# A change to a kernel

A Trainium2 kernel in raw Bass. Each change is traced through the code before it is run; then its result is given, and at the end why.

## The inputs

The reference program's inputs, by name, type and shape:

~~~text
x: float32 [6250, 64]
src: int32 [200000]
dst: int32 [200000]
edge_attr_64: float32 [200000, 64]
L0_gnn_Wl: float32 [64, 64]
L0_gnn_Wr: float32 [64, 64]
L0_gnn_att: float32 [1, 4, 16]
L0_gnn_W1: float32 [64, 128]
L0_gnn_b1: float32 [64]
L0_gnn_W2: float32 [64, 64]
L0_gnn_b2: float32 [64]
L1_gnn_W1: float32 [64, 128]
L1_gnn_b1: float32 [128]
L1_gnn_W2: float32 [128, 64]
L1_gnn_b2: float32 [64]
L1_gnn_bn_gamma: float32 [64]
L1_gnn_bn_beta: float32 [64]
~~~

## The kernel

This version passes the check below. Parts that the changes do not touch are left out, as marked.

~~~python
from contextlib import ExitStack
import numpy as np
import concourse.bass as bass
from concourse import mybir
F32 = mybir.dt.float32
BF16 = mybir.dt.bfloat16
I32 = mybir.dt.int32
ALU = mybir.AluOpType
ACT = mybir.ActivationFunctionType
AX = mybir.AxisListType
P = 128
N, E, D = 6250, 200000, 64
HEADS = 4
DH = D // HEADS
SLOPE = 0.2
LN_EPS = 1e-5
BN_EPS = 1e-5
BLOCKS = -(-N // P)
LAST = N - (BLOCKS - 1) * P
EDGE_TILES = 8
EDGE_GROUP = EDGE_TILES * P
EDGE_GROUPS = -(-E // EDGE_GROUP)
FULL_EDGES = (EDGE_GROUPS - 1) * EDGE_GROUP
TAIL_PARTS = (E - FULL_EDGES) // EDGE_TILES
EDGE_COLS = EDGE_GROUPS * EDGE_TILES
FULL_COLS = EDGE_COLS - EDGE_TILES
GROUP_TILES = 4
GROUP = GROUP_TILES * P
LOG_P, LOG_ROW = 7, 12
ROW = 1 << LOG_ROW
SORT_LOG = LOG_P + LOG_ROW
NODE_BITS = 13
NODE_MASK = (1 << NODE_BITS) - 1
KEY_BIT = 1 << (2 * NODE_BITS + 1)
NO_KEY = float(np.array([KEY_BIT | ((1 << 2 * NODE_BITS) - 1)], np.int32).view(np.float32)[0])
CHUNKS = 13
CHUNK_ROWS = 32
GROUPS = 832
assert GROUPS * GROUP >= 2 * E + BLOCKS * (GROUP - 1) and GROUPS * GROUP <= 1 << SORT_LOG
TILES = GROUPS * GROUP_TILES
CHUNK_GROUPS = GROUPS // CHUNKS
CHUNK_TILES = TILES // CHUNKS
ROW_TILES = CHUNK_TILES // CHUNK_ROWS
SCAN = ROW_TILES * P
STEP_GROUPS = 2
STEP_TILES = STEP_GROUPS * GROUP_TILES
STEP = STEP_TILES * P
STEPS = GROUPS // STEP_GROUPS
CHUNK_STEPS = STEPS // CHUNKS
GATHER_SLOTS = 8
LAG = 4
PAD = GATHER_SLOTS * STEP_TILES
SORTED_STEPS = (1 << SORT_LOG) // STEP
FAR = 8192.0
BIG = 1e30
ACCW = DH + 1
SHIFT = 16384
def at_least(eng, sem, value):
    if isinstance(value, int) and value <= 0:
        return
    eng.wait_ge(sem, value)
def load_blocks(eng, tile, dram, sem):
    full = (BLOCKS - 1) * P
    eng.dma_start(tile[:, 0:BLOCKS - 1, :], dram[0:full, :].rearrange("(b p) f -> p b f", p=P)).then_inc(sem, 16)
    eng.dma_start(tile[0:LAST, BLOCKS - 1, :], dram[full:N, :]).then_inc(sem, 16)
def store_blocks(eng, dram, tile, sem):
    full = (BLOCKS - 1) * P
    eng.dma_start(dram[0:full, :].rearrange("(b p) f -> p b f", p=P), tile[:, 0:BLOCKS - 1, :]).then_inc(sem, 16)
# ... lines 69 to 79 stand in the diff
    chain.link(nc_reduce(dve, m.mean[:, :], x[:, :, :]))
    chain.link(dve.tensor_scalar(m.mean[:, :], m.mean[:, :], 1.0 / D, None, ALU.mult))
    spread = m.mean[:, :].unsqueeze(2).to_broadcast([P, BLOCKS, D])
    chain.link(dve.tensor_tensor(h[:, :, :], x[:, :, :], spread, ALU.subtract))
    chain.link(dve.tensor_tensor(square[:, :, :], h[:, :, :], h[:, :, :], ALU.mult))
    chain.link(nc_reduce(dve, m.var[:, :], square[:, :, :]))
    dve.tensor_scalar(m.var[:, :], m.var[:, :], 1.0 / D, LN_EPS, ALU.mult, ALU.add).then_inc(s_var, 1)
    dve.wait_ge(s_std, turn)
    chain.link(dve.reciprocal(m.rstd[:, :], m.rstd[:, :]))
    chain.link(dve.tensor_tensor(m.mean[:, :], m.rstd[:, :], m.rstd[:, :], ALU.mult))
    chain.link(dve.tensor_tensor(m.mean[:, :], m.mean[:, :], m.var[:, :], ALU.mult))
    chain.link(dve.tensor_scalar(m.mean[:, :], m.mean[:, :], -0.5, 1.5, ALU.mult, ALU.add))
    chain.link(dve.tensor_tensor(m.rstd[:, :], m.rstd[:, :], m.mean[:, :], ALU.mult))
    spread = m.rstd[:, :].unsqueeze(2).to_broadcast([P, BLOCKS, D])
    return dve.scalar_tensor_tensor(h[:, :, :], h[:, :, :], 0.0, spread, ALU.max, ALU.mult)
def nc_reduce(dve, out, in_, op=ALU.add):
    return dve.tensor_reduce(out, in_, AX.X, op)
def build(nc, t, out, stop=None):
    with ExitStack() as whole:
        m = Memory()
        m.nc, m.t, m.out = nc, t, out
        def sb(name, shape, dt, ctx=whole):
            return ctx.enter_context(nc.sbuf_tensor(name, shape, dt))
        def sem(name):
            return whole.enter_context(nc.semaphore(name))
        m.sb, m.sem = sb, sem
        m.bank = [whole.enter_context(nc.psum_tensor(f"bank{i}", [P, 512], F32)) for i in range(8)]
        m.gr_table = nc.dram_tensor("gr_table", (N, D), F32).ap()
        m.h2_table = nc.dram_tensor("h2_table", (N, D), F32).ap()
        m.gl_table = nc.dram_tensor("gl_table", (BLOCKS, P, D), F32).ap()
        m.gr_rows = nc.dram_tensor("gr_rows", (STEPS, P, STEP_TILES * D), F32).ap()
        m.place_rows = nc.dram_tensor("place_rows", (SORTED_STEPS, STEP), BF16).ap()
        m.pen_rows = nc.dram_tensor("pen_rows", (SORTED_STEPS, SCAN), BF16).ap()
        m.h = sb("h_sb", [P, BLOCKS, D], F32)
        m.src = sb("src_sb", [P, EDGE_COLS], I32)
        m.dst = sb("dst_sb", [P, EDGE_COLS], I32)
        m.ident = sb("ident", [P, P], F32)
        m.ident_bf = sb("ident_bf", [P, P], BF16)
        m.ones = sb("ones", [P, P], F32)
        m.iota_row = sb("iota_row", [P, P], F32)
        m.iota_node = sb("iota_node", [P, BLOCKS], F32)
        m.att = sb("att_sb", [P, D], F32)
        m.w1t_out = sb("w1t_out", [D, D], F32)
        m.w1t_h = sb("w1t_h", [D, D], F32)
        m.b1_l0 = sb("b1_l0", [D, 1], F32)
        m.w2t = sb("w2t", [D, D], F32)
        m.b2_l0 = sb("b2_l0", [P, D], F32)
        m.w1_l1 = sb("w1_l1", [D, 2 * D], F32)
        m.b1_l1 = sb("b1_l1", [2 * D, 1], F32)
        m.w2_l1 = sb("w2_l1", [2 * D, D], F32)
        m.cols_l1 = sb("cols_l1", [D, 3], F32)
        m.mean = sb("mean", [P, BLOCKS], F32)
        m.var = sb("var", [P, BLOCKS], F32)
# ... lines 133 to 175 left out
    nc, t, sb, sem, bank = m.nc, m.t, m.sb, m.sem, m.bank
# ... lines 177 to 411 left out
def sort(m, ctx):
    nc, sb, sem, bank = m.nc, m.sb, m.sem, m.bank
    bits = sb("bits", [P, LOG_P], I32, ctx)
    sign = sb("sign", [P, LOG_P + 1], F32, ctx)
    turn = sb("turn", [P, LOG_P + 1], F32, ctx)
# ... lines 417 to 421 left out
    turns = 2 * LOG_P
# ... lines 423 to 426 left out
    with nc.Block() as block:
# ... lines 428 to 431 left out
        def _(dve):
# ... lines 433 to 456 left out
            c.link(dve.tensor_copy(turn[:, 0:1], sign[:, 0:1]))
            c.link(dve.tensor_tensor(turn[:, 1:LOG_P + 1], sign[:, 1:LOG_P + 1], sign[:, 0:LOG_P], ALU.mult))
# ... lines 459 to 462 left out
            c.link(dve.tensor_scalar(m.keys[at][:, :], m.keys[at][:, :], turn[:, 0:1], None, ALU.mult))
            within = [1 << i for i in reversed(range(LOG_ROW))]
            for stage in range(LOG_ROW, SORT_LOG + 1):
# ... lines 466 to 488 left out
                else:
                    passes(within[1:-split], at, 0, ROW)
                    at = (at + LOG_ROW - 1 - split) % 2
                    for half in range(2):
                        passes(within[-split:], at, half * HALF, HALF)
                        done = m.keys[(at + split) % 2][:, half * HALF:(half + 1) * HALF]
                        c.link(dve.tensor_scalar(done, done, turn[:, which + 1:which + 2], None, ALU.mult))
# ... lines 496 to 501 left out
        def _(pe):
            for n in range(turns):
# ... lines 504 to 512 left out
        def _(act):
            for n in range(turns):
# ... lines 515 to 518 left out
def decode(m, ctx, final):
    nc, sb, sem, bank = m.nc, m.sb, m.sem, m.bank
# ... lines 521 to 526 left out
    before = sb("before", [P, 1], F32, ctx)
# ... lines 528 to 539 left out
    with nc.Block() as block:
        @block.sync
        def _(sp):
            sp.wait_ge(s_seg, 1)
            sp.dma_start(before[1:P, :], seg[0:P - 1, ROW - 1:ROW]).then_inc(s_before, 16)
# ... lines 545 to 563 left out
        def _(dve):
            c = Chain(dve, s_chain)
            key = keys[:, :].bitcast(I32)
            c.link(dve.memset(before[:, :], -1.0))
# ... lines 568 to 577 left out
            c.link(dve.tensor_tensor(pad_f[:, 0:1], seg[:, 0:1], before[:, :], ALU.not_equal))
# ... lines 579 to 590 left out
def attention(m, ctx):
    nc, sb, sem, bank = m.nc, m.sb, m.sem, m.bank
    U = GATHER_SLOTS
    V = 4
    outer = CHUNK_STEPS // U
    SW = STEP_TILES * D
    PAIRS = STEP_TILES * HEADS
    rows = [sb(f"rows{k}", [P, STEP_TILES, D], F32, ctx) for k in range(U)]
    rows2 = [sb(f"rows_again{k}", [P, STEP_TILES, D], F32, ctx) for k in range(V)]
    stage = [sb(f"stage{k}", [P, STEP_TILES], I32, ctx) for k in range(U)]
    place_b = [sb(f"place_b{k}", [P, STEP], BF16, ctx) for k in range(V)]
    hot_t = [sb(f"hot_t{k}", [P, STEP], F32, ctx) for k in range(LAG)]
    gl_s = [sb(f"gl_step{k}", [P, STEP_GROUPS, D], F32, ctx) for k in range(U)]
    hot2 = [sb(f"hot_sum{k}", [P, STEP_TILES, P], BF16, ctx) for k in range(LAG)]
    fore = sb("fore", [P, SCAN], F32, ctx)
    z, leaky = (fore[:, i * SW:(i + 1) * SW].rearrange("p (g f) -> p g f", f=D) for i in range(2))
    wide = sb("wide", [P, SW + STEP_TILES * HEADS * ACCW], F32, ctx)
    top = wide[:, 0:SCAN]
    weighed = wide[:, 0:SW].rearrange("p (g f) -> p g f", f=D)
    rest = wide[:, SW:].rearrange("p (g w) -> p g w", g=STEP_TILES)
    terms = sb("terms", [P, PAIRS, ACCW], F32, ctx)
    parts = [sb(f"parts{k}", [P, STEP_TILES, 3, HEADS * ACCW], BF16, ctx) for k in range(LAG)]
    scores = sb("scores", [P, CHUNK_TILES, HEADS], F32, ctx)
    weights = sb("weights", [P, CHUNK_TILES, HEADS], F32, ctx)
    score_s = sb("score_s", [P, SCAN], F32, ctx)
    pen_s = sb("pen_s", [P, SCAN + 1], BF16, ctx)
    edge_cols = sb("edge_cols", [P, 4], F32, ctx)
    init = sb("init", [P, 2], F32, ctx)
    least = sb("least", [1, HEADS, CHUNK_ROWS + 1], F32, ctx)
    latest = sb("latest", [1, HEADS, CHUNK_ROWS + 1], F32, ctx)
    ahead = sb("ahead", [1, HEADS, CHUNK_ROWS + 1], F32, ctx)
    link = sb("link", [1, HEADS, CHUNK_ROWS], F32, ctx)
    back = sb("back", [1, HEADS, CHUNK_ROWS], F32, ctx)
    inits = sb("inits", [1, 2, P], F32, ctx)
    same = sb("same", [1, HEADS], F32, ctx)
    newer = sb("newer", [1, HEADS], F32, ctx)
    again = sb("again", [1, HEADS + 1], F32, ctx)
    again_all = sb("again_all", [P, HEADS + 1], F32, ctx)
    is_node = sb("is_node", [P, 1], F32, ctx)
    factor = sb("factor", [P, HEADS], F32, ctx)
    s_staged = sem("s_staged")
    s_pool = sem("s_pool")
    s_sp = sem("s_sp")
    s_gath = [sem(f"s_gath{k}") for k in range(U)]
    s_store = [sem(f"s_store{k}") for k in range(U)]
    s_load = [sem(f"s_load{k}") for k in range(V)]
    s_place = [sem(f"s_place{k}") for k in range(V)]
    s_gl = [sem(f"s_gl{k}") for k in range(U)]
    s_hot = sem("s_hot")
    s_hi, s_rest, s_mid, s_parts = sem("s_hi"), sem("s_rest"), sem("s_mid"), sem("s_parts")
    s_step = sem("s_step")
    s_z, s_leaky, s_weighed = sem("s_z"), sem("s_leaky"), sem("s_weighed")
    s_score = sem("s_score")
    s_dve_wait = sem("s_dve_wait")
    s_terms = sem("s_terms")
    s_acc = sem("s_acc")
    s_chain = sem("s_att_dve")
    s_pens = sem("s_pens")
    s_sorted = sem("s_sorted")
    s_scores_ps = sem("s_scores_ps")
    s_score_s = sem("s_score_s")
    s_edge, s_edge_ps = sem("s_edge"), sem("s_edge_ps")
    s_inits, s_inits_ps = sem("s_inits"), sem("s_inits_ps")
    s_again_arg, s_again = sem("s_again_arg"), sem("s_again")
# ... lines 655 to 678 stand in the diff
    def place_loads(j, k):
        return (j * (U // V) + k // V + 1) * 16
    with nc.Block() as block:
        @block.gpsimd
        def _(pool):
            def body(j):
                for k in range(U):
                    q = U * j + k
                    at_least(pool, s_store[k], j * 16)
                    at_least(pool, s_z, q - U + 1)
                    pool.wait_ge(s_staged, q + 1)
                    pool.sem_inc(s_pool, 1)
# ... lines 691 to 698 stand in the diff
            def load_place(q, slot):
                at_least(sp, s_hot, q - V + 1)
                sp.dma_start(place_b[slot][:, :], m.place_rows[bass.ds(q, 1), :].to_broadcast([P, STEP])
                             ).then_inc(s_place[slot], 16)
            def load_left(q, slot):
                for i in range(STEP_GROUPS):
                    blk = sp.value_load(m.blk_i[0:1, bass.ds(q * STEP_GROUPS + i, 1)], min_val=0, max_val=BLOCKS - 1)
                    sp.dma_start(gl_s[slot][:, i, :], m.gl_table[bass.ds(blk, 1), :, :].rearrange("b p f -> p (b f)")
                                 ).then_inc(s_gl[slot], 16)
            def body(part, j, first):
                for k in range(U):
                    q, r = U * j + k, U * j + k - CHUNK_STEPS
                    if part.sum:
                        at_least(sp, s_terms, r - V + 1)
                        sp.dma_start(rows2[k % V][:, :, :].rearrange("p g f -> p (g f)"),
                                     m.gr_rows[bass.ds(r, 1), :, :].rearrange("q p f -> p (q f)")
                                     ).then_inc(s_load[k % V], 16)
                    if part.score:
                        load_place(q + LAG + 2, (k + LAG + 2) % V)
                        load_left(q + LAG + 2, (k + LAG + 2) % U)
                        sp.wait_ge(s_gath[k], (j + 1) * 16 * STEP_TILES)
                        sp.dma_start(m.gr_rows[bass.ds(q, 1), :, :].rearrange("q p f -> p (q f)"),
                                     rows[k][:, :, :].rearrange("p g f -> p (g f)")).then_inc(s_store[k], 16)
            for q in range(LAG + 2):
# ... lines 723 to 734 stand in the diff
        @block.tensor
        def _(pe):
            def left(slot, loads):
                pe.wait_ge(s_gl[slot], loads * 16 * STEP_GROUPS)
                for g in range(STEP_TILES):
                    last = pe.matmul(bank[slot % LAG][:, g * D:(g + 1) * D], hot_t[slot % LAG][:, g * P:(g + 1) * P],
                                     gl_s[slot][:, g // GROUP_TILES, :], start=True, stop=True)
                return last
            def scatter(slot):
                for g in range(STEP_TILES):
                    last = pe.matmul(sums_of(slot, g // GROUP_TILES), hot2[slot][:, g, :],
                                     parts[slot][:, g, :, :].rearrange("p w f -> p (w f)"),
                                     start=g % GROUP_TILES == 0, stop=g % GROUP_TILES == GROUP_TILES - 1)
                return last
            def body(part, j, first):
                for k in range(U):
                    q = U * j + k
                    if part.sum:
                        pe.wait_ge(s_parts, q - CHUNK_STEPS + 1)
                    else:
                        pe.wait_ge(s_hot, q + LAG + 1)
                    if part.score:
                        last = left((k + LAG) % U, j + (k + LAG) // U + 1)
                    if part.sum:
                        last = scatter(k % LAG)
                    last.then_inc(s_step, 1)
            def scan(part):
                c = part.c
                pe.wait_ge(s_sorted, c + 1)
                if part.sum:
                    pe.wait_ge(s_acc, c * CHUNK_GROUPS)
                for g in range(ROW_TILES):
                    last = pe.transpose(bank[6 + g // HALF][:, g % HALF * P:(g % HALF + 1) * P], top[:, g * P:(g + 1) * P],
                                        m.ident[:, :])
                last.then_inc(s_scores_ps, 1)
                pe.wait_ge(s_score_s, 2 * (c + 1))
                pe.wait_ge(s_edge, c + 1)
                for v in range(4):
                    last = pe.transpose(bank[6][0:1, v * P:(v + 1) * P], edge_cols[:, v:v + 1], m.ident[:, :])
                last.then_inc(s_edge_ps, 1)
                if part.sum:
                    pe.wait_ge(s_again, c)
                    pe.wait_ge(s_inits, c + 1)
                    pe.matmul(bank[7][:, 2:3 + HEADS], m.ones[0:1, :], again[:, :], start=True, stop=True)
                else:
                    pe.wait_ge(s_inits, c + 1)
                for v in range(2):
                    last = pe.transpose(bank[7][:, v:v + 1], inits[0:1, v, :], m.ident[0:1, 0:1])
                last.then_inc(s_inits_ps, 1)
                pe.wait_ge(s_exp, c + 1)
                for g in range(ROW_TILES):
                    last = pe.transpose(bank[6 + g // HALF][:, g % HALF * P:(g % HALF + 1) * P],
                                        score_s[:, g * P:(g + 1) * P], m.ident[:, :])
                last.then_inc(s_back_ps, 1)
            for q in range(LAG):
# ... lines 790 to 799 stand in the diff
        @block.scalar
        def _(act):
            def load_pens(c):
                for h in range(HEADS):
                    act.dma_start(pen_s[h * CHUNK_ROWS:(h + 1) * CHUNK_ROWS, 0:SCAN],
                                  m.pen_rows[bass.ds(c * CHUNK_ROWS, CHUNK_ROWS), :]).then_inc(s_pens, 16)
            load_pens(0)
            def body(part, j, first):
                if not part.sum:
                    return
                for k in range(U):
                    r = U * j + k - CHUNK_STEPS
                    act.wait_ge(s_terms, r + 1)
                    nc.scalar.copy(parts[k % LAG][:, :, 0, :], terms_by_tile).then_inc(s_hi, 1)
                    act.wait_ge(s_rest, r + 1)
                    nc.scalar.copy(parts[k % LAG][:, :, 1, :], rest[:, :, :]).then_inc(s_mid, 1)
# ... lines 816 to 822 stand in the diff
                nc.scalar.copy(top[:, :].rearrange("p (g h r) -> p g h r", g=ROW_TILES, h=HEADS),
                               scores[:, :, :].rearrange("p (r g) h -> p g h r", g=ROW_TILES)
                               ).then_inc(s_sorted, 1)
                act.wait_ge(s_scores_ps, c + 1)
                nc.scalar.copy(score_s[:, 0:HALF * P], bank[6][:, :]).then_inc(s_score_s, 1)
                if part.sum:
                    act.wait_ge(s_again_arg, c)
# ... lines 830 to 841 stand in the diff
            chain = Chain(dve, s_chain)
            att = m.att[:, :].unsqueeze(1).to_broadcast([P, STEP_TILES, D])
            places = m.iota_row[:, :].unsqueeze(1).to_broadcast([P, STEP_TILES, P])
            def hot_of(q, slot, place_slot, loads):
                dve.wait_ge(s_place[place_slot], loads)
                dve.tensor_scalar(hot_t[slot][:, :], place_b[place_slot][:, :], m.iota_node[:, 0:1], None, ALU.is_equal
                                  ).then_inc(s_hot, 1)
            def stage_of(k, q):
                return dve.tensor_scalar(stage[k][:, :], m.row_of[:, bass.ds(q * STEP_TILES, STEP_TILES)], 0.0, None,
                                         ALU.add)
            def accumulate(r, slot, i):
                blk = dve.value_load(m.blk_i[0:1, bass.ds(r * STEP_GROUPS + i, 1)], min_val=0, max_val=BLOCKS - 1)
                sums = m.acc[:, bass.ds(blk, 1), :, :].rearrange("p b w f -> p (b w f)")
                at_least(dve, s_acc, STEP_GROUPS * r + i)
                dve.tensor_tensor(sums, sums, sums_of(slot, i), ALU.add).then_inc(s_acc, 1)
            def body(part, j, first):
                for k in range(U):
# ... lines 859 to 867 stand in the diff
                        dve.tensor_tensor(z[:, :, :], bank[k % LAG][:, 0:SW].rearrange("p (g f) -> p g f", f=D),
                                          rows[k][:, :, :], ALU.add).then_inc(s_z, 1)
                    if part.sum:
                        weight = weights[:, bass.ds(tile, STEP_TILES), :].rearrange("p g h -> p (g h)")
                        dve.wait_ge(s_load[k % V], place_loads(j - outer, k))
                        dve.tensor_tensor(terms[:, :, 0:DH],
                                          rows2[k % V][:, :, :].rearrange("p g (h f) -> p (g h) f", f=DH),
                                          weight.unsqueeze(2).to_broadcast([P, PAIRS, DH]), ALU.mult)
                        dve.tensor_copy(terms[:, :, DH:ACCW], weight.unsqueeze(2)).then_inc(s_terms, 1)
                    if add:
                        accumulate(r - LAG, k % LAG, 0)
                    if part.score:
                        hot_of(q + LAG, k % LAG, (k + LAG) % V, place_loads(j, k + LAG))
                        dve.wait_ge(s_z, q + 1)
                        dve.scalar_tensor_tensor(leaky[:, :, :], z[:, :, :], SLOPE, z[:, :, :], ALU.mult,
                                                 ALU.max).then_inc(s_leaky, 1)
                    if add:
                        accumulate(r - LAG, k % LAG, 1)
                    if part.sum:
                        dve.wait_ge(s_hi, r + 1)
                        dve.tensor_tensor(rest[:, :, :], terms_by_tile, parts[k % LAG][:, :, 0, :], ALU.subtract
                                          ).then_inc(s_rest, 1)
                        at = m.place[:, bass.ds(r * STEP_TILES, STEP_TILES)].unsqueeze(2).to_broadcast([P, STEP_TILES, P])
                        dve.tensor_tensor(hot2[k % LAG][:, :, :], places, at, ALU.is_equal)
                    if part.score:
                        dve.wait_ge(s_leaky, q + 1)
                        dve.tensor_tensor(weighed[:, :, :], leaky[:, :, :], att, ALU.mult).then_inc(s_weighed, 1)
                        at_least(dve, s_gath[(k - 1) % U], (j + (k > 0)) * 16 * STEP_TILES)
                        stage_of((k - 1) % U, q + U - 1).then_inc(s_staged, 1)
                    if part.sum:
                        dve.wait_ge(s_mid, r + 1)
                        dve.tensor_tensor(parts[k % LAG][:, :, 2, :], rest[:, :, :], parts[k % LAG][:, :, 1, :], ALU.subtract
                                          ).then_inc(s_parts, 1)
                    if part.score:
                        dve.wait_ge(s_weighed, q + 1)
                        dve.sem_inc(s_dve_wait, 1)
                        nc_reduce(dve, scores[:, bass.ds(tile, STEP_TILES), :].rearrange("p g h -> p (g h)"),
                                  weighed[:, :, :].rearrange("p g (h f) -> p (g h) f", f=DH)).then_inc(s_score, 1)
            def scan(part):
                c = part.c
                down = slice(None, None, -1)
                dve.wait_ge(s_pens, (c + 1) * 16 * HEADS)
                dve.tensor_copy(edge_cols[:, 0:1], pen_s[:, 0:1])
                nc_reduce(dve, edge_cols[:, 1:2], pen_s[:, 1:SCAN], ALU.min)
                dve.wait_ge(s_scores_ps, c + 1)
                dve.tensor_copy(score_s[:, HALF * P:], bank[7][:, :]).then_inc(s_score_s, 1)
                dve.wait_ge(s_score_s, 2 * (c + 1))
                chain.link(dve.tensor_tensor_scan(fore[:, :], pen_s[:, 0:SCAN], score_s[:, :], -BIG, ALU.add, ALU.max))
                chain.link(dve.tensor_tensor_scan(top[:, down], pen_s[:, 1:SCAN + 1][:, down], score_s[:, down], -BIG,
                                                  ALU.add, ALU.max))
                dve.tensor_copy(edge_cols[:, 2:3], fore[:, SCAN - 1:SCAN])
                dve.tensor_copy(edge_cols[:, 3:4], top[:, 0:1]).then_inc(s_edge, 1)
# ... lines 920 to 925 left out
                chain.link(dve.tensor_tensor(link[:, :, 0:CHUNK_ROWS - 1], ahead[:, :, 2:], others[:, :, 0:CHUNK_ROWS - 1],
                                             ALU.add))
                chain.link(dve.tensor_copy(inits[:, 1, :].rearrange("p (h r) -> p h r", h=HEADS)[:, :, 0:CHUNK_ROWS - 1],
                                           ahead[:, :, 2:]))
                chain.link(dve.tensor_scalar(same[:, :], ahead[:, :, 1], 0.0, None, ALU.is_equal))
                chain.link(dve.tensor_tensor_scan(ahead[:, :, :].rearrange("p h r -> p (h r)"),
                                                  least[:, :, :].rearrange("p h r -> p (h r)"),
                                                  latest[:, :, :].rearrange("p h r -> p (h r)"), -BIG, ALU.add, ALU.max))
                chain.link(dve.tensor_tensor_scan(back[:, :, :].rearrange("p h r -> p (h r)")[:, down],
                                                  link[:, :, :].rearrange("p h r -> p (h r)")[:, down],
                                                  bank[6][0:1, 3 * P:4 * P][:, down], -BIG, ALU.add, ALU.max))
                if part.sum:
                    chain.link(dve.tensor_tensor(newer[:, :], latest[:, :, 0], back[:, :, 0], ALU.max))
                    chain.link(dve.tensor_tensor(newer[:, :], latest[:, :, 0], newer[:, :], ALU.subtract))
                    chain.link(dve.tensor_copy(again[:, HEADS:HEADS + 1], m.place[0:1, bass.ds(c * CHUNK_TILES, 1)]))
                    dve.tensor_tensor(again[:, 0:HEADS], newer[:, :], same[:, :], ALU.mult).then_inc(s_again_arg, 1)
                chain.link(dve.tensor_copy(inits[:, 0, :].rearrange("p (h r) -> p h r", h=HEADS), ahead[:, :, 0:CHUNK_ROWS]))
                before = inits[:, 1, :].rearrange("p (h r) -> p h r", h=HEADS)[:, :, 0:CHUNK_ROWS - 1]
                dve.tensor_tensor(before, before, back[:, :, 1:], ALU.add).then_inc(s_inits, 1)
                chain.link(dve.tensor_copy(latest[:, :, 0], ahead[:, :, CHUNK_ROWS]))
                dve.wait_ge(s_inits_ps, c + 1)
                chain.link(dve.tensor_copy(init[:, :], bank[7][:, 0:2]))
                if part.sum:
                    chain.link(dve.tensor_copy(again_all[:, :], bank[7][:, 2:3 + HEADS]))
                chain.link(dve.tensor_tensor_scan(fore[:, :], pen_s[:, 0:SCAN], score_s[:, :], init[:, 0:1], ALU.add, ALU.max))
                chain.link(dve.tensor_tensor_scan(top[:, down], pen_s[:, 1:SCAN + 1][:, down], score_s[:, down], init[:, 1:2],
                                                  ALU.add, ALU.max))
                chain.link(dve.tensor_tensor(top[:, :], top[:, :], fore[:, :], ALU.max))
                dve.tensor_tensor(score_s[:, :], score_s[:, :], top[:, :], ALU.subtract).then_inc(s_arg, 1)
                if part.sum:
                    blk = dve.value_load(m.blk_i[0:1, bass.ds(c * CHUNK_GROUPS, 1)], min_val=0, max_val=BLOCKS - 1)
                    chain.link(dve.tensor_scalar(is_node[:, :], m.iota_node[:, 0:1], again_all[:, HEADS:HEADS + 1], None,
                                                 ALU.is_equal))
                    chain.link(dve.tensor_scalar(factor[:, :], again_all[:, 0:HEADS], -1.0, is_node[:, 0:1], ALU.add,
                                                 ALU.mult))
                    chain.link(dve.tensor_scalar(factor[:, :], factor[:, :], 1.0, None, ALU.add))
                    sums = m.acc[:, bass.ds(blk, 1), :, :].rearrange("p b w (h f) -> p (b w) h f", f=ACCW)
                    chain.link(dve.tensor_tensor(sums, sums, factor[:, :].unsqueeze(1).unsqueeze(3).to_broadcast(
                        [P, 3, HEADS, ACCW]), ALU.mult))
                dve.wait_ge(s_back_ps, c + 1)
                out, in_ = half_of_weights(1)
                dve.tensor_copy(out, in_).then_inc(s_weights_dve, 1)
                dve.wait_ge(s_weights_dve, c + 1)
                dve.wait_ge(s_weights_act, c + 1)
            for k in range(U - 1):
                stage_of(k, k).then_inc(s_staged, 1)
            chain.link(dve.memset(m.acc[:, :, :, :], 0.0))
            dve.memset(pen_s[:, SCAN:SCAN + 1], 0.0)
            dve.memset(least[:, :, :], -BIG)
            dve.memset(latest[:, :, :], -BIG)
            dve.memset(link[:, :, :], -BIG)
            chain.link(dve.memset(inits[:, :, :], -BIG))
            for q in range(LAG):
# ... lines 979 to 985 stand in the diff
                        for g in range(STEP_GROUPS):
# ... lines 987 to 999 stand in the diff
    mixed = sb("mixed", [P, BLOCKS, D], F32, ctx)
    mixed_t = [sb(f"mixed_t{i}", [D, 512], F32, ctx) for i in range(2)]
    normed_t = [sb(f"normed_t{i}", [D, 512], F32, ctx) for i in range(2)]
    hidden_t = [sb(f"hidden_t{i}", [D, 512], F32, ctx) for i in range(2)]
    s_x = sem("s_x_again")
    s_preset = sem("s_x_preset")
    s_layer1 = sem("s_layer1")
    s_chain = sem("s_nodes0_dve")
    s_mixed = sem("s_mixed")
    s_in_ps, s_in = sem("s_in_ps"), sem("s_in")
    s_hid_ps, s_hid = sem("s_hid_ps"), sem("s_hid")
    s_out_ps, s_add = sem("s_out_ps"), sem("s_add")
    s_var, s_std = sem("s_var1"), sem("s_std1")
    s_h2, s_stored = sem("s_h2"), sem("s_h2_stored")
    rounds = [(b, min(4, BLOCKS - b)) for b in range(0, BLOCKS, 4)]
    with nc.Block() as block:
        @block.gpsimd
        def _(pool):
            pool.iota(m.nodes[:, :], [[1, BLOCKS * P]], base=0, channel_multiplier=0,
                      allow_small_or_imprecise_dtypes=True).then_inc(s_layer1, 1)
            pool.memset(m.agg[:, :, :], 0.0).then_inc(s_layer1, 1)
            pool.tensor_copy(m.dst_f[:, :], m.dst[:, :]).then_inc(s_layer1, 1)
            pool.wait_ge(s_layer1, 3)
        @block.sync
        def _(sp):
            sp.wait_ge(s_preset, 1)
            load_blocks(sp, m.x, m.t["x"], s_x)
            sp.wait_ge(s_h2, 1)
            store_blocks(sp, m.h2_table, m.h, s_stored)
            sp.wait_ge(s_stored, 32)
        @block.tensor
        def _(pe):
            def turned(r):
                b, n = rounds[r]
                if r >= 2:
                    pe.wait_ge(s_in, 2 * r - 2)
                for i in range(n):
                    pe.transpose(bank[r % 2][0:D, i * P:(i + 1) * P], mixed[:, b + i, :], m.ident[:, :])
                    last = pe.transpose(bank[6 + r % 2][0:D, i * P:(i + 1) * P], m.h[:, b + i, :], m.ident[:, :])
                last.then_inc(s_in_ps, 1)
            def hidden(r):
                n = rounds[r][1]
                pe.wait_ge(s_in, 2 * r + 2)
                if r >= 2:
                    pe.wait_ge(s_hid, r - 1)
                hid = bank[2 + r % 2][0:D, 0:n * P]
                pe.matmul(hid, m.w1t_out[:, :], mixed_t[r % 2][:, 0:n * P], start=True, stop=False)
                pe.matmul(hid, m.w1t_h[:, :], normed_t[r % 2][:, 0:n * P], start=False, stop=True).then_inc(s_hid_ps, 1)
            def output(r):
                n = rounds[r][1]
                pe.wait_ge(s_hid, r + 1)
                if r >= 2:
# ... lines 1052 to 1110 left out
def messages(m, ctx):
    nc, sb, sem, bank = m.nc, m.sb, m.sem, m.bank
    attrs = m.t["edge_attr_64"]
    U = 4
# ... lines 1115 to 1128 left out
    assert EDGE_GROUPS % U == 0
    last_i = EDGE_GROUPS // U - 1
    def loop(eng, body):
        body(0)
        with eng.Fori(1, last_i) as i:
            body(i)
        body(last_i)
    def steps_before(eng, g):
        return eng.value_load(m.step_of[0:1, bass.ds(g, 1)], min_val=0, max_val=BLOCKS * EDGE_GROUPS)
    with nc.Block() as block:
        @block.gpsimd
        def _(pool):
            def body(i):
                for k in range(U):
                    g = U * i + k
                    at_least(pool, s_first_ps, g - U + 1)
                    at_least(pool, s_done, g - U + 1)
                    pool.wait_ge(s_staged, g + 1)
                    pool.sem_inc(s_pool, 1)
                    for e in range(EDGE_TILES):
                        pool.indirect_dma_start(rows[k][:, e, :], None, m.h2_table[:, :],
                                                bass.IndirectOffsetOnAxis(stage[k][:, e:e + 1], 0)).then_inc(s_gath[k], 16)
            loop(pool, body)
        @block.sync
        def _(sp):
            full = attrs[0:FULL_EDGES, :].rearrange("(g p t) f -> g p (t f)", p=P, t=EDGE_TILES)
            tail = attrs[FULL_EDGES:E, :].rearrange("(p t) f -> p (t f)", t=EDGE_TILES)
            def body(i):
                for k in range(U):
                    g = U * i + k
                    at_least(sp, s_message, g - U + 1)
                    if isinstance(g, int) and g == EDGE_GROUPS - 1:
                        sp.dma_start(edge[k][0:TAIL_PARTS, :, :].rearrange("p t f -> p (t f)"), tail).then_inc(s_edge[k], 16)
                    else:
                        sp.dma_start(edge[k][:, :, :].rearrange("p t f -> p (t f)"),
                                     full[bass.ds(g, 1), :, :].rearrange("g p f -> p (g f)")).then_inc(s_edge[k], 16)
            loop(sp, body)
        @block.tensor
        def _(pe):
            def body(i):
                for k in range(U):
                    g = U * i + k
                    pe.wait_ge(s_message, g + 1)
                    for e in range(EDGE_TILES):
                        last = pe.matmul(bank[k % 2][:, 0:D], hot[k % 2][:, e, :], rows[k][:, e, :], start=e == 0,
                                         stop=e == EDGE_TILES - 1)
                    last.then_inc(s_first_ps, 1)
                    before, end = steps_before(pe, g), steps_before(pe, g + 1)
                    with pe.If_lt(pe.to_reg(before), pe.to_reg(end)), pe.Fori(before, end) as r:
                        pe.wait_ge(s_hot, r + 1)
                        for e in range(EDGE_TILES):
                            last = pe.matmul(bank[2][:, 0:D], hot_more[:, e, :], rows[k][:, e, :], start=e == 0,
                                             stop=e == EDGE_TILES - 1)
                        last.then_inc(s_sum_ps, 1)
            loop(pe, body)
        @block.vector
        def _(dve):
# ... lines 1186 to 1191 left out
            def add_first(g, k, steps):
                blk = dve.value_load(m.first_of[0:1, bass.ds(g, 1)], min_val=0, max_val=BLOCKS - 1)
                sums = m.agg[:, bass.ds(blk, 1), :].rearrange("p b f -> p (b f)")
                at_least(dve, s_agg, steps + g)
                dve.wait_ge(s_first_ps, g + 1)
                dve.tensor_tensor(sums, sums, bank[k][:, 0:D], ALU.add).then_inc(s_agg, 1)
            def body(i):
                for k in range(U):
                    g = U * i + k
                    if not (isinstance(g, int) and g > EDGE_GROUPS - U):
                        at_least(dve, s_gath[(k - 1) % U], (i + (k > 0)) * 16 * EDGE_TILES)
                        stage_of((k - 1) % U, g + U - 1).then_inc(s_staged, 1)
                    before = steps_before(dve, g)
                    blk = dve.value_load(m.first_of[0:1, bass.ds(g, 1)], min_val=0, max_val=BLOCKS - 1)
                    if not (isinstance(g, int) and g == 0):
                        add_first(g - 1, 1 - k % 2, before)
                    hot_of(hot[k % 2], g, blk)
                    dve.wait_ge(s_edge[k], (i + 1) * 16)
                    dve.wait_ge(s_gath[k], (i + 1) * 16 * EDGE_TILES)
                    dve.tensor_tensor(rows[k][:, :, :], rows[k][:, :, :], edge[k][:, :, :], ALU.add).then_inc(s_message, 1)
                    moved = dve.value_load(m.shift[0:1, bass.ds(g, 1)], min_val=SHIFT - BLOCKS * EDGE_GROUPS,
                                           max_val=SHIFT + BLOCKS)
                    end = steps_before(dve, g + 1)
                    with dve.If_lt(dve.to_reg(before), dve.to_reg(end)), dve.Fori(before, end) as r:
                        blk = nc.s_assert_within(r + moved - SHIFT, 0, BLOCKS - 1, skip_runtime_bounds_check_because=
                                                 "the steps of a group are blocks of its dst")
                        hot_of(hot_more, g, blk).then_inc(s_hot, 1)
                        at_least(dve, s_agg, r + g)
                        dve.wait_ge(s_sum_ps, r + 1)
                        sums = m.agg[:, bass.ds(blk, 1), :].rearrange("p b f -> p (b f)")
                        dve.tensor_tensor(sums, sums, bank[2][:, 0:D], ALU.add).then_inc(s_agg, 1)
                    dve.engine_nop().then_inc(s_done, 1)
            for k in range(U - 1):
                stage_of(k, k).then_inc(s_staged, 1)
            loop(dve, body)
            add_first(EDGE_GROUPS - 1, 1, steps_before(dve, EDGE_GROUPS))
def message_nodes(m, ctx):
    nc, sb, sem, bank = m.nc, m.sb, m.sem, m.bank
# ... lines 1230 to 1244 left out
    part = sb("part_sums", [D, len(rounds)], F32, ctx)
    turns = [(b, min(8, BLOCKS - b)) for b in range(0, BLOCKS, 8)]
    with nc.Block() as block:
        @block.tensor
        def _(pe):
# ... lines 1250 to 1278 left out
            for r, (b, n) in enumerate(turns):
# ... lines 1280 to 1310 left out
        def _(dve):
# ... lines 1312 to 1335 left out
            for r, (b, n) in enumerate(turns):
# ... lines 1337 to 1341 left out
        def _(sp):
            sp.wait_ge(s_add, len(turns))
# ... lines 1344 to 1361 left out
~~~

## The check

Each version is built for the chip and then run in the instruction-level simulator with its race detector on. The run must end, and the outputs must be finite and agree with the reference within bounds. A version can fail by a data race, a semaphore race, a deadlock, NaN or inf, wrong values, a read of memory that it has not written, or a refusal by the build. The simulator fills memory that was never written with NaN and refuses most reads of bytes that still belong to an earlier tile. The race detector takes semaphore waits and drains, with what follows from them, as order. Queue order serves between TensorE's matmuls and transposes, except in the row-tile case below; on another engine it does not order a compute instruction's write after an earlier compute instruction's read, whatever the distance. It also counts as data races, when nothing orders them, two engines on one PSUM bank and 32-partition quadrant, reads included; two matmuls from different row tiles of one tiling mode into one bank and quadrant; and two Pool instructions in which different Q7 cores both read or both write the same 16 partitions, the cores being counted from each operand's start partition. A wait on an engine's compute instruction covers its earlier compute instructions. Most reads of SBUF or PSUM bytes last written under another tensor's name are refused, padding included.

## Change 1, to the kernel above

~~~diff
--- before.py
+++ after.py
@@ -69,11 +69,11 @@
     eng.dma_start(dram[full:N, :], tile[0:LAST, BLOCKS - 1, :]).then_inc(sem, 16)
 class Chain:
     def __init__(self, eng, sem):
-        self.eng, self.sem, self.n, self.turns = eng, sem, 0, 0
+        self.eng, self.sem, self.n = eng, sem, 0
     def link(self, ins):
         self.n += 1
         ins.then_inc(self.sem, 1)
-        self.eng.wait_ge(self.sem, self.turns + self.n)
+        self.eng.wait_ge(self.sem, self.n)
 class Memory:
     pass
 def layernorm_steps(m, chain, dve, x, h, square, s_var, s_std, turn):
@@ -655,24 +655,18 @@
     s_arg, s_exp = sem("s_arg"), sem("s_exp")
     s_back_ps = sem("s_back_ps")
     s_weights_act, s_weights_dve = sem("s_weights_act"), sem("s_weights_dve")
-    SCAN_LINKS = 24
     HALF = ROW_TILES // 2
     class Part:
         def __init__(self, c):
-            known = isinstance(c, int)
             self.c = c
-            self.score = not known or c < CHUNKS
-            self.sum = not known or c >= 1
-    def loop(eng, part, body):
-        body(part, part.c * outer, True)
-        with eng.Fori(part.c * outer + 1, part.c * outer + outer) as j:
-            body(part, j, False)
-    def walk(eng, turn):
-        for c in range(2):
+            self.score = c < CHUNKS
+            self.sum = c >= 1
+    def loop(part, body):
+        for i in range(outer):
+            body(part, part.c * outer + i, i == 0)
+    def walk(turn):
+        for c in range(CHUNKS + 1):
             turn(Part(c))
-        with eng.Fori(2, CHUNKS) as c:
-            turn(Part(c))
-        turn(Part(CHUNKS))
     def sums_of(slot, i):
         return bank[4 + slot][:, i * 3 * HEADS * ACCW:(i + 1) * 3 * HEADS * ACCW]
     terms_by_tile = terms[:, :, :].rearrange("p (g h) w -> p g (h w)", h=HEADS)
@@ -691,8 +685,7 @@
                     for g in range(STEP_TILES):
                         pool.indirect_dma_start(rows[k][:, g, :], None, m.gr_table[:, :],
                                                 bass.IndirectOffsetOnAxis(stage[k][:, g:g + 1], 0)).then_inc(s_gath[k], 16)
-            body(0)
-            with pool.Fori(1, CHUNKS * outer) as j:
+            for j in range(CHUNKS * outer):
                 body(j)
         @block.sync
         def _(sp):
@@ -723,12 +716,12 @@
                 load_place(q, q % V)
                 load_left(q, q)
             def turn(part):
-                loop(sp, part, body)
+                loop(part, body)
                 if part.score:
                     for k in range(U):
                         sp.wait_ge(s_store[k], (part.c * outer + outer) * 16)
                     sp.sem_inc(s_sp, 1)
-            walk(sp, turn)
+            walk(turn)
             for q in range(STEPS + LAG + 2 - V, STEPS + LAG + 2):
                 sp.wait_ge(s_place[q % V], (q // V + 1) * 16)
                 sp.wait_ge(s_gl[q % U], (q // U + 1) * 16 * STEP_GROUPS)
@@ -790,10 +783,10 @@
                 pe.wait_ge(s_hot, q + 1)
                 left(q, 1).then_inc(s_step, 1)
             def turn(part):
-                loop(pe, part, body)
+                loop(part, body)
                 if part.score:
                     scan(part)
-            walk(pe, turn)
+            walk(turn)
         def half_of_weights(i):
             return (weights[:, :, :].rearrange("p (r g) h -> p g h r", g=ROW_TILES)[:, i * HALF:(i + 1) * HALF],
                     bank[6 + i][:, :].rearrange("p (g h r) -> p g h r", g=HALF, h=HEADS))
@@ -816,7 +809,7 @@
             def turn(part):
                 c = part.c
                 if part.sum:
-                    loop(act, part, body)
+                    loop(part, body)
                 if not part.score:
                     return
                 act.wait_ge(s_score, (c + 1) * CHUNK_STEPS)
@@ -830,12 +823,12 @@
                     nc.scalar.activation(again[:, 0:HEADS], again[:, 0:HEADS], ACT.Exp).then_inc(s_again, 1)
                 act.wait_ge(s_arg, c + 1)
                 nc.scalar.activation(score_s[:, :], score_s[:, :], ACT.Exp).then_inc(s_exp, 1)
-                if not isinstance(c, int) or c + 1 < CHUNKS:
+                if c + 1 < CHUNKS:
                     load_pens(c + 1)
                 act.wait_ge(s_back_ps, c + 1)
                 out, in_ = half_of_weights(0)
                 nc.scalar.copy(out, in_).then_inc(s_weights_act, 1)
-            walk(act, turn)
+            walk(turn)
             act.wait_ge(s_pens, (CHUNKS + 1) * 16 * HEADS)
         @block.vector
         def _(dve):
@@ -859,9 +852,6 @@
                     q, r = U * j + k, U * j + k - CHUNK_STEPS
                     add = part.sum and not (first and k < LAG)
                     tile = q * STEP_TILES - part.c * CHUNK_TILES
-                    if not isinstance(tile, int):
-                        tile = nc.s_assert_within(tile, 0, CHUNK_TILES - STEP_TILES, skip_runtime_bounds_check_because=
-                                                  "a chunk's steps are its tiles")
                     dve.wait_ge(s_step, q + 1)
                     if part.score:
                         dve.wait_ge(s_gath[k], (j + 1) * 16 * STEP_TILES)
@@ -979,7 +969,7 @@
                 hot_of(q, q, q % V, (q // V + 1) * 16)
             def turn(part):
                 c = part.c
-                loop(dve, part, body)
+                loop(part, body)
                 if part.sum:
                     for i in range(LAG):
                         dve.wait_ge(s_step, c * CHUNK_STEPS + CHUNK_STEPS + i + 1)
@@ -987,13 +977,8 @@
                             accumulate((c - 1) * CHUNK_STEPS + CHUNK_STEPS - LAG + i, i, g)
                     dve.wait_ge(s_acc, c * CHUNK_GROUPS)
                 if part.score:
-                    before = chain.n
-                    if not isinstance(c, int):
-                        chain.turns = (c - 2) * SCAN_LINKS
                     scan(part)
-                    if part.sum:
-                        assert chain.n - before == SCAN_LINKS, chain.n - before
-            walk(dve, turn)
+            walk(turn)
 def attention_nodes(m, ctx):
     nc, sb, sem, bank = m.nc, m.sb, m.sem, m.bank
     share = sb("share", [P, BLOCKS * HEADS], F32, ctx)
~~~

### Trace

1. Hunks, in order.
 - `Chain`: drops `turns`; `link` waits on `self.n` alone. Touches every chain semaphore.
 - `Part`, `loop`, `walk`, `SCAN_LINKS`: the `Fori` loops over steps and chunks become Python `range` loops; `Part.score` and `Part.sum` lose `known`.
 - Pool: `for j in range(CHUNKS * outer)`. Touches `s_store`, `s_z`, `s_staged`, `s_pool`, `s_gath`, `rows`, `stage`.
 - SP, PE, ACT: `loop` and `walk` lose the engine argument; ACT's `load_pens` guard loses `not isinstance`.
 - DVE `body`: the `s_assert_within` on `tile` goes.
 - DVE `turn`: the `chain.turns` assignment and the count assertion go.

2. Constants. `GROUPS = 832`, `STEPS = 416`, `CHUNK_STEPS = 32`, `U = 8`, `outer = 4`, `TILES = 3328`, `CHUNK_TILES = 256`, `CHUNK_GROUPS = 64`. No tile, bank or semaphore is added, so no space sum is due.

3. Trip sets. The old `walk` gave chunks 0, 1, then 2 to 12, then 13. The new one gives `range(14)`, the same 0 to 13 in order. The old `loop` gave `4c` with `first` True, then `4c+1` to `4c+3` with False. The new one gives `4c + i` with `i == 0`. For c = 0 that is j = 0..3, for c = 7 it is 28..31, for c = 13 it is 52..55. Pool gave 0 and 1..51 and now gives 0..51. Identical sets and orders.

4. Does `Part` change its flags? For a register c in 2..12 both flags were True. Now `c < 13` and `c >= 1` are True for those. c = 0 gives score only, c = 13 gives sum only, as before. Closed by the two comparisons.

5. Can an integer make `at_least` skip a wait that the register form kept? `at_least` returns only for an integer of 0 or less, and a semaphore is never below 0, so a skipped wait was satisfied anyway.
 - Pool, j = 0: `j * 16` is 0 and skipped; j = 1 waits for 16; j = 51 waits for 816. For `s_z`, q = 7 gives 0 and q = 8 gives 1.
 - SP, r = 0..3 gives `r - V + 1` from -3 to 0, skipped; r = 4 waits for 1.
 - DVE, `at_least(dve, s_gath[(k - 1) % U], (j + (k > 0)) * 16 * STEP_TILES)`: j = 0, k = 0 skips; j = 20, k = 3 waits for 2688 on slot 2.
 No needed order is lost.

6. Chain counting. In the old code, chunk 2 was traced once with `chain.turns = (c - 2) * SCAN_LINKS`, and each wait was `n + 24(c-2)`. The removed assertion fixed 24 links per scan with `part.sum`. Let B be the count after chunk 1. Old wait number i of chunk c: B + i + 24(c-2). New: `self.n` starts chunk c at B + 24(c-2) and reaches the same value. Example, chunk 5, link 10: B + 82 both ways. Does a chain link sit inside `body`, where unrolling would multiply it? The printed `body`, `hot_of`, `stage_of` and `accumulate` increment `s_place`, `s_hot`, `s_staged`, `s_acc`, `s_z` and others, never `chain`. The counts hold.

7. Do other users of `Chain` depend on `turns`? It started at 0 and is set only in the removed line, on the attention chain. For `layernorm_steps` and the other chains, `0 + n` equals `n`.

8. Index ranges now checked as constants.
 - `load_place(q + LAG + 2, ...)`: q = 415 gives row 421, and `SORTED_STEPS = 524288 / 1024 = 512`. Inside.
 - `load_left`: column 421·2 + 1 = 843 of `m.blk_i`; its declaration is left out. The old last dynamic trip reached the same column at run time.
 - `stage_of(k-1, q + U - 1)`: 422·8 = 3376 to 3384 of `m.row_of`; declaration left out, though `PAD = 64` gives 3392 if it is the padding used.
 - `gr_rows[bass.ds(q, 1)]` reaches 415 on the store, and r = 415 on the load at part 13 (q = 447). Inside 416.
 - `tile = q * 8 - c * 256`: c = 0 gives 0..248, c = 7, q = 224 gives 0, c = 13, q = 447 gives 248. Eight tiles from 248 end at 256, so `scores` and `weights` are not overrun.
 - `pen_rows`: c = 12 reads 32 rows from 384, within 512.

9. `load_pens` guard: with integer c, c = 0..11 load 1..12. The old register chunks 2..12 always loaded, so chunk 12 loaded chunk 13 too. Now c = 12 has `12 + 1 < 13` False, so it does not load. The totals then differ. Old loads: 0 by the prologue, 1 and 2 by c = 0, 1, and 3..13 by the loop, that is 14 calls and 14·64 = 896 on `s_pens`. New: 1 + 12 = 13 calls, 13·64 = 832.

10. Who waits for that? The ACT tail reads `act.wait_ge(s_pens, (CHUNKS + 1) * 16 * HEADS)`, that is 14·16·4 = 896. It is a context line, unchanged by the diff. Question: does another line raise `s_pens`? The only printed increment is `.then_inc(s_pens, 16)` in `load_pens`, four per call. `load_pens` is called by `load_pens(0)` and under the guard; the omitted lines of the attention function are 920 to 925, within DVE's `scan`. With 832 reached and 896 awaited, the ACT stream stays on its last wait.

11. Does DVE survive until then? Its `dve.wait_ge(s_pens, (c + 1) * 16 * HEADS)` at c = 12 needs 832, which is reached. So scans, the sums of part 13 and the ACT copies of part 13 all complete; then ACT stands at 896 for ever and the block never ends.

12. Remaining places. Integer forms of all operands already occurred in `Part(0)` and `Part(1)`, so no new operand kind arises. Waits grow to 52·128 = 6656 on `s_gath`; the message loop already has an integer 49·128 = 6272. Value loads are repeated more often, about 832 on SP, and whether registers run out is not shown; the passing code already emits 108 there in one stream.

13. Weighing. Index, chain and slot arithmetic all match the old trips, and no ordering edge is lost. The one certain divergence is the final `s_pens` wait: 832 against 896, on every schedule. The forecast is a hang on ACT at the end of the attention block; a build refusal for register count is a lesser possibility.

Verdict before the run: it deadlocks (chance of passing: 3 in 100).

### Result

The version deadlocked.

~~~text
DeadlockException: Deadlock detected!
simulate(): machine quiescent with 5 timeline(s) still parked — deadlock:
  The program has branches, so an instruction said to be still to come may never run.
  Core 0: ACT is stuck at I-62734 (UnconditionalBranch, just after kernel.py:808): s_pens (Sem189) is 832 and must be >= 896. Everything found on this core that adds to it has run; ACT I-38037 (DMACopy, kernel.py:797) is the last in program order.
  Core 0: SP is stuck at I-62743 (EventSemaphore, just before kernel.py:64): barrier_Pool_Activation_PE_DVE_SP_release (Sem97) is 0 and must be >= 1. PL I-62746 (EventSemaphore, just before kernel.py:1003) would add 4, but comes 1 instruction after I-62745, where PL is stuck; 3 more instructions would add to it.
  Core 0: DVE is stuck at I-62741 (EventSemaphore, just before kernel.py:1077): barrier_Pool_Activation_PE_DVE_SP_release (Sem97) is 0 and must be >= 1. PL I-62746 (EventSemaphore, just before kernel.py:1003) would add 4, but comes 1 instruction after I-62745, where PL is stuck; 3 more instructions would add to it.
  Core 0: PE is stuck at I-62739 (EventSemaphore, just before kernel.py:1022): barrier_Pool_Activation_PE_DVE_SP_release (Sem97) is 0 and must be >= 1. PL I-62746 (EventSemaphore, just before kernel.py:1003) would add 4, but comes 1 instruction after I-62745, where PL is stuck; 3 more instructions would add to it.
  ... the rest is left out
~~~

## Trying a fix

Steps 9 and 10 found this fault: the message has ACT parked with s_pens (Sem189) at 832 against 896, their two totals. The other printed engines only stand at the block's barrier. The tail must ask for CHUNKS calls of load_pens instead of CHUNKS + 1.

~~~diff
--- before.py
+++ after.py
@@ -830,5 +830,5 @@
                 nc.scalar.copy(out, in_).then_inc(s_weights_act, 1)
             walk(turn)
-            act.wait_ge(s_pens, (CHUNKS + 1) * 16 * HEADS)
+            act.wait_ge(s_pens, CHUNKS * 16 * HEADS)
         @block.vector
         def _(dve):
~~~

The tail then waits for 13 * 16 * 4 = 832, the value that the run reached, so ACT leaves the block and the barrier can release. DVE's largest wait on s_pens is also 832, and no load is left in flight. The run had stopped in this block, so later blocks are untried with this version; their chains count as before, since turns was 0 there. A second fault is unlikely. Chance of passing: 93 in 100.

The patched version passed the check.

The patched version passed in the simulator, not on a chip, so the lowered wait ends the block and the later blocks run too. It cures the fault. "must ask for CHUNKS calls" is too strong: restoring the extra load at c = 12 would also reach the total. Against the original kernel it gives up only the unused load of chunk 13, which change 1 had already dropped.

## Why change 1 failed

A wait above the total of all increments never passes, and the code alone gives both totals. Before the change, the guard's `not isinstance(c, int)` was true for each register chunk, so chunk 12 issued an unused load that made up the final count. A chip would hang too: the Trainium skill's page on debugging hangs names unsatisfiable semaphore waits as a usual cause.

The trace in hindsight. The forecast before the run was right, and steps 9 and 10 decided it. Step 11 also holds: DVE's last scan needs no more than the loads that were issued.

Step 6 has one false item: it lists `s_place` among what DVE's `body` and its helpers increment, but `hot_of` only waits on it, and SP's `load_place` raises it. Its conclusion, that no chain link sits there, stands.



The doubt over registers is settled, since the program was built and the patched version ran to its end. Step 8 left the widths of `m.blk_i` and `m.row_of` to unprinted declarations; the patched version shows no fault there.

To carry over. When a runtime loop over chunks is unrolled in Python, re-evaluate each guard that tests `isinstance(c, int)` for each trip, and recount the total of each semaphore it touches against every wait on that semaphore.
